# A change to a kernel

A Trainium2 kernel in Tile for eight cores. Each change is traced through the code before it is run; then its result is given, and at the end why.

## The inputs

From the reference program:

~~~python
kernel_name = 'mk_seq_preln_d1_jaxref_r4_07a966'
~~~

The reference program's inputs, by name, type and shape, before any split over the cores:

~~~text
L0_attn_x: bfloat16 [4, 512, 512]
L0_attn_Wq: bfloat16 [512, 512]
L0_attn_bq: bfloat16 [512]
L0_attn_Bq: bfloat16 [16, 512]
L0_attn_Aq: bfloat16 [512, 16]
L0_attn_Wk: bfloat16 [512, 512]
L0_attn_bk: bfloat16 [512]
L0_attn_Bk: bfloat16 [16, 512]
L0_attn_Ak: bfloat16 [512, 16]
L0_attn_Wv: bfloat16 [512, 512]
L0_attn_bv: bfloat16 [512]
L0_attn_Bv: bfloat16 [16, 512]
L0_attn_Av: bfloat16 [512, 16]
L0_attn_Wo: bfloat16 [512, 512]
L0_attn_bo: bfloat16 [512]
L0_attn_Bo: bfloat16 [16, 512]
L0_attn_Ao: bfloat16 [512, 16]
L0_ffn_w_gate: bfloat16 [512, 2048]
L0_ffn_w_up: bfloat16 [512, 2048]
L0_ffn_w_down: bfloat16 [2048, 512]
~~~

## The kernel

This version passes the check below.

~~~python
from concourse import mybir
import concourse.bass as bass
from concourse.libnrt import PhysicalAddress, get_dma_mask_from_physical
from concourse.replica_groups import logical_to_physical_core_id
from concourse.masks import make_identity
BF = mybir.dt.bfloat16
F32 = mybir.dt.float32
ALU = mybir.AluOpType
ACTF = mybir.ActivationFunctionType
AX = mybir.AxisListType
Pool = mybir.EngineType.Pool
def input_shard_spec():
    s = {"L0_attn_x": (("core_a", "core_b"), None, None)}
    for n in "qkv":
        s["L0_attn_W" + n] = ("hbm", None)
        s["L0_attn_A" + n] = ("hbm", None)
        s["L0_attn_b" + n] = ("hbm",)
    return s
def _peer(arm, r):
    base = arm.logical - arm.logical % 8
    phys = logical_to_physical_core_id(base + r, arm.node_id_4)
    pa = PhysicalAddress.from_phys(phys, node_id=arm.node_id_4)
    return pa, get_dma_mask_from_physical(arm.pa.phys, phys)
def kernel(tc, ins, outs):
    nc = tc.nc
    out = outs[0]
    g = lambda n: ins["L0_attn_" + n]
    PE, DVE, ACT, GP, SP = nc.tensor, nc.vector, nc.scalar, nc.gpsimd, nc.sync
    SCALE = 32 ** -0.5
    U32 = mybir.dt.uint32
    U16 = mybir.dt.uint16
    with tc.sbuf_pool(name="c", bufs=1) as cp, tc.sbuf_pool(name="w", bufs=2) as wp, tc.psum_pool(name="ps", bufs=1) as pp:
        T = lambda shape, name, dt=BF: cp.tile(shape, dt, name=name)
        psA = lambda shape, name, dt=F32: pp.tile(shape, dt, name=name, tag="A", bufs=2)
        psS = lambda shape, name, dt=F32: pp.tile(shape, dt, name=name, tag="S", bufs=2)
        psV = lambda shape, name, dt=F32: pp.tile(shape, dt, name=name, tag="V", bufs=2)
        wn = T([128, 3, 2, 512], "wn")
        xnat = T([128, 4, 512], "xnat")
        bnat = T([96, 512], "bnat")
        bon = T([16, 512], "bon")
        boT = T([128, 4, 16], "boT")
        anat = T([128, 3, 2, 16], "anat")
        bcol = T([128, 3, 2, 1], "bcol")
        won = T([128, 4, 512], "won")
        aon = T([128, 4, 16], "aon")
        aoT = T([33, 512], "aoT")
        rcv = T([128, 2, 256], "rcv")
        every = T([128, 8, 2, 512], "every")
        ident = T([128, 128], "ident")
        ones = T([128, 512], "ones")
        neg1 = T([128, 128], "neg1")
        ax = T([128, 3, 2, 128], "ax")
        stt = T([128, 4, 32], "stt")
        toT = T([33, 256], "toT")
        mcs = [T([128, 128], "mc%d" % i) for i in range(3)]
        zero = lambda eng, ap: eng.memset(ap.bitcast(U32), 0)
        DVE.memset(ones[:], 1.0)
        zero(DVE, bnat[:])
        make_identity(nc, ident[:])
        GP.memset(neg1[:], -1.0)
        half = T([128, 4, 2], "half", F32)
        GP.memset(half[:, :, 0:1], -0.5)
        GP.memset(half[:, :, 1:2], 0.5)
        epst = T([128, 1], "epst", F32)
        GP.memset(epst[:], 1e-5)
        zero(GP, ax[:])
        zero(GP, stt[:])
        for m in mcs:
            zero(GP, m[:])
        zero(GP, rcv[:])
        zero(GP, every[:])
        zero(GP, aoT[0:32, :])
        zero(GP, toT[0:32, :])
        GP.memset(toT[32:33, :], 1.0)
        pid = SP.partition_id()
        h = pid % 2
        ACT.dma_start(out=wn[:, 0], in_=g("Wq")[:, :].rearrange("(t p) d -> p t d", p=128))
        xr = g("x")[0]
        SP.dma_start(out=xnat[:, 0:2], in_=xr[bass.ds((1 - h) * 256, 256), :].rearrange("(t p) d -> p t d", p=128))
        SP.dma_start(out=xnat[:, 2:4], in_=xr[bass.ds(h * 256, 256), :].rearrange("(t p) d -> p t d", p=128))
        for i, n in enumerate("qkv"):
            SP.dma_start(out=bnat[(0, 16, 64)[i]:(0, 16, 64)[i] + 16, :], in_=g("B" + n)[:, :])
        SP.dma_start(out=wn[:, 1], in_=g("Wk")[:, :].rearrange("(t p) d -> p t d", p=128))
        for i, n in enumerate("qkv"):
            SP.dma_start(out=anat[:, i], in_=g("A" + n)[:, :].rearrange("(t p) r -> p t r", p=128))
        SP.dma_start(out=wn[:, 2], in_=g("Wv")[:, :].rearrange("(t p) d -> p t d", p=128))
        for i, n in enumerate("qkv"):
            SP.dma_start(out=bcol[:, i], in_=g("b" + n)[:].rearrange("(t p o) -> p t o", p=128, o=1))
        SP.dma_start(out=bon[:, 0:256], in_=g("Bo")[:, bass.ds(h * 256, 256)])
        SP.dma_start(out=bon[:, 256:512], in_=g("Bo")[:, bass.ds((1 - h) * 256, 256)])
        wov = g("Wo")
        SP.dma_start(out=won[:, :, 0:256], in_=wov[:, bass.ds(h * 256, 256)].rearrange("(t p) d -> p t d", p=128))
        SP.dma_start(out=won[:, :, 256:512], in_=wov[:, bass.ds((1 - h) * 256, 256)].rearrange("(t p) d -> p t d", p=128))
        SP.dma_start(out=aon[:], in_=g("Ao")[:, :].rearrange("(t p) r -> p t r", p=128))
        SP.dma_start(out=aoT[32:33, :], in_=g("bo")[:].rearrange("(o d) -> o d", o=1))
        wg = T([128, 4, 2048], "wg")
        wu = T([128, 4, 2048], "wu")
        wd = T([128, 4, 4, 512], "wd")
        wgv = ins["L0_ffn_w_gate"][:, :].rearrange("(t p) i -> p t i", p=128)
        wuv = ins["L0_ffn_w_up"][:, :].rearrange("(t p) i -> p t i", p=128)
        wdv = ins["L0_ffn_w_down"][:, :].rearrange("(b p a) d -> p b a d", p=128, a=4)
        for c in range(2):
            SP.dma_start(out=wg[:, :, c * 1024:(c + 1) * 1024], in_=wgv[:, :, c * 1024:(c + 1) * 1024])
            SP.dma_start(out=wu[:, :, c * 1024:(c + 1) * 1024], in_=wuv[:, :, c * 1024:(c + 1) * 1024])
            SP.dma_start(out=wd[:, 2 * c:2 * c + 2], in_=wdv[:, 2 * c:2 * c + 2])
        ACT.preload_act_table_set("natural_log_exp_and_others")
        with tc.collective(replica_groups=[list(range(8))], shared_outs=[every[:], rcv[:]], sems=3) as cc, tc.manual_schedule(engines={mybir.EngineType.PE, mybir.EngineType.Activation, mybir.EngineType.DVE}):
            p = psV([128, 512], "warm")
            for i in range(6):
                PE.matmul(p[:], ones[:, 0:128], ones[:], start=True, stop=True)
            wT = T([128, 4, 768], "wT")
            def wtr(i, eng):
                p = (psV if i == 2 else psS)([128, 4, 256], "wtp", BF)
                for ot in range(2):
                    for dt in range(4):
                        PE.transpose(p[:, dt, ot * 128:ot * 128 + 128], wn[:, i, ot, dt * 128:dt * 128 + 128], ident[:])
                eng(wT[:, :, i * 256:(i + 1) * 256], p[:])
            xT = T([128, 4, 512], "xT")
            st6 = T([128, 4, 6], "st6", F32)
            mv = T([128, 4, 2], "mv", F32)
            wtr(0, ACT.copy)
            def xtr(c):
                xp = psA([128, 4, 256], "xtp", BF)
                for t in (2 * c, 2 * c + 1):
                    for dt in range(4):
                        PE.transpose(xp[:, dt, (t % 2) * 128:(t % 2) * 128 + 128], xnat[:, t, dt * 128:dt * 128 + 128], ident[:])
                    DVE.bn_stats(st6[:, t], xnat[:, t])
                for t in (2 * c, 2 * c + 1):
                    DVE.bn_aggr(mv[:, t], st6[:, t])
                ACT.copy(xT[:, :, c * 256:c * 256 + 256], xp[:])
            xtr(0)
            bT = T([128, 4, 96], "bT")
            p = psV([128, 4, 96], "btp", BF)
            for dt in range(4):
                PE.transpose(p[:, dt], bnat[:, dt * 128:dt * 128 + 128], ident[0:96, 0:96])
            ACT.copy(bT[:], p[:])
            xtr(1)
            wtr(1, DVE.tensor_copy)
            rs = T([128, 4, 2], "rs", F32)
            lnv = T([128, 4, 1], "lnv", F32)
            rhl = T([128, 4, 2], "rhl")
            ACT.activation(lnv[:], mv[:, :, 1:2], ACTF.Ln, bias=epst[:])
            rstd, std = rs[:, :, 0:1], rs[:, :, 1:2]
            ACT.activation(rstd, lnv[:], ACTF.Exp, scale=-0.5)
            ACT.activation(std, lnv[:], ACTF.Exp, scale=0.5)
            wtr(2, ACT.copy)
            DVE.tensor_copy(stt[:, :, 0:2], mv[:, :, 0:1].to_broadcast([128, 4, 2]))
            DVE.tensor_tensor(stt[:, :, 2:4], mv[:, :, 0:1].to_broadcast([128, 4, 2]), stt[:, :, 0:2], ALU.subtract)
            DVE.tensor_copy(rhl[:, :, 0:1], rstd)
            DVE.tensor_tensor(rhl[:, :, 1:2], rstd, rhl[:, :, 0:1], ALU.subtract)
            DVE.tensor_copy(stt[:, :, 4:5], std)
            DVE.tensor_tensor(stt[:, :, 5:6], std, stt[:, :, 4:5], ALU.subtract)
            lt = T([128, 512], "lt")
            lp = psA([128, 512], "ltp")
            qT = T([128, 2, 512], "qT")
            kT = T([128, 2, 512], "kT")
            v = T([128, 4, 256], "v")
            axT = T([128, 768], "axT")
            pj = {}
            def pmain(hg, i, ps):
                p = pj[hg, i] = ps([128, 512], "qkp")
                c0 = i * 256 + hg * 128
                def mm(dt):
                    PE.matmul(p[:], wT[:, dt, c0:c0 + 128], xT[:, dt], start=(dt == 0), stop=False)
                return [lambda dt=dt: mm(dt) for dt in range(4)]
            def pfin(hg, i):
                p = pj[hg, i]
                c0 = i * 256 + hg * 128
                PE.matmul(p[:], axT[:, c0:c0 + 128], lt[:], start=False, stop=True)
                DVE.tensor_tensor((qT, kT)[i][:, hg], p[:], rbc[:], ALU.mult)
            def vproj(t):
                p = psV([128, 256], "vp")
                for dt in range(4):
                    PE.matmul(p[:], xT[:, dt, t * 128:t * 128 + 128], wT[:, dt, 512:768], start=(dt == 0), stop=False)
                PE.matmul(p[:], lt[:, t * 128:t * 128 + 128], axT[:, 512:768], start=False, stop=True)
                ACT.activation(v[:, t], p[:], ACTF.Copy, scale=rs[:, t, 0:1])
            bw = psV([128, 112], "bw")
            def wsums(p, c, i):
                for ot in range(2):
                    for dt in range(4):
                        c0 = i * 256 + ot * 128
                        PE.matmul(p[:, c + ot:c + ot + 1], wT[:, dt, c0:c0 + 128], ones[:, 0:1], start=(dt == 0), stop=(dt == 3))
            wsums(bw, 96, 0)
            for dt in range(4):
                PE.matmul(bw[:, 0:96], ones[:, 0:128], bT[:, dt], start=(dt == 0), stop=(dt == 3))
            for dt in range(2):
                PE.matmul(lp[0:96, :], bT[:, dt], xT[:, dt], start=(dt == 0), stop=False)
            wsums(bw, 98, 1)
            for dt in range(2, 4):
                PE.matmul(lp[0:96, :], bT[:, dt], xT[:, dt], start=False, stop=(dt == 3))
            wsums(bw, 100, 2)
            for t in range(4):
                PE.matmul(lp[96:128, t * 128:t * 128 + 128], stt[:, t], ident[:], start=True, stop=True, tile_position=(0, 96))
            ACT.copy(lt[:], lp[:])
            p = psV([128, 512], "rbp")
            for t in range(4):
                for e in range(2):
                    PE.matmul(p[:, t * 128:t * 128 + 128], rhl[:, t, e:e + 1].to_broadcast([128, 128]), ident[:], start=(e == 0), stop=(e == 1))
            rbc = T([128, 512], "rbc", F32)
            ACT.copy(rbc[:], p[:])
            for f in pmain(0, 0, psS):
                f()
            ab = T([128, 3, 2, 16], "ab", F32)
            abs_ = T([128, 3, 2], "abs_", F32)
            wsn = T([128, 3, 2, 1], "wsn", F32)
            DVE.tensor_tensor(ab[:, 0:2], anat[:, 0:2], bw[:, 0:32].rearrange("p (w o r) -> p w o r", w=2, o=1).to_broadcast([128, 2, 2, 16]), ALU.mult)
            DVE.tensor_tensor(ab[:, 2:3], anat[:, 2:3], bw[:, 64:80].rearrange("p (w o r) -> p w o r", w=1, o=1).to_broadcast([128, 1, 2, 16]), ALU.mult)
            DVE.tensor_reduce(abs_[:], ab[:], AX.X, ALU.add)
            for w, r in ((0, 0), (1, 16), (0, 32), (1, 48), (2, 64)):
                GP.tensor_scalar(ax[:, w, :, r:r + 16], anat[:, w], 0.5, 0.0, ALU.mult, ALU.add)
            GP.tensor_copy(ax[:, :, :, 100:102], bcol[:].to_broadcast([128, 3, 2, 2]))
            def axstep(n, w0, w1, wsp):
                w = slice(w0, w1)
                if n == 0:
                    DVE.scalar_tensor_tensor(wsn[:, w, :, 0], abs_[:, w], -0.5, wsp.rearrange("p (w o) -> p w o", o=2), ALU.mult, ALU.subtract)
                elif n == 1:
                    DVE.tensor_copy(ax[:, w, :, 96:97], wsn[:, w])
                elif n == 2:
                    DVE.tensor_tensor(ax[:, w, :, 97:98], wsn[:, w], ax[:, w, :, 96:97], ALU.subtract)
                elif n == 3:
                    DVE.tensor_copy(ax[:, w, :, 98:100], ax[:, w, :, 96:98])
                else:
                    p = psV([128, (w1 - w0) * 256], "axp", BF)
                    for i in range(w0, w1):
                        for ot in range(2):
                            c0 = (i - w0) * 256 + ot * 128
                            PE.transpose(p[:, c0:c0 + 128], ax[:, i, ot], ident[:])
                    ACT.copy(axT[:, w0 * 256:w1 * 256], p[:])
            for n in range(5):
                axstep(n, 0, 3, bw[:, 96:102])
            DVE.tensor_tensor(lt[32:64, :], lp[0:32, :], lt[0:32, :], ALU.subtract)
            for f in pmain(0, 1, psS):
                f()
            pfin(0, 0)
            pfin(0, 1)
            snd = T([128, 2, 256], "snd")
            own = T([128, 2, 256], "own")
            UN = [(0, 0), (1, 0), (0, 1), (1, 1), (2, 0), (2, 1), (3, 0), (3, 1)]
            st = {}
            def S(u, j):
                qt, hg = UN[u]
                s = psS([128, 512], "s")
                r = slice(32 * j, 32 * j + 32)
                PE.matmul(s[:], qT[r, hg, qt * 128:qt * 128 + 128], kT[r, hg, :], start=True, stop=True)
                DVE.tensor_reduce(mcs[u % 3][:, 32 * j:32 * j + 1], s[:], AX.X, ALU.max)
            def mx(u, nf):
                mf = psV([128, 512], "mf")
                for i in range(nf):
                    PE.matmul(mf[:, 128:512], ones[:, 0:128], ones[:, 0:384], start=True, stop=True)
                mp = mf[:, 0:64].bitcast(BF)
                PE.transpose(mp, mcs[u % 3][:], ident[:])
                st[u, "m"] = wp.tile([128, 1, 128], BF, name="mT", bufs=3)
                ACT.copy(st[u, "m"][:, 0], mp)
            def fill(n):
                mf = psV([128, 512], "mf")
                for i in range(n):
                    PE.matmul(mf[:, 128:512], ones[:, 0:128], ones[:, 0:384], start=True, stop=True)
            def ST(u, pr, extra):
                qt, hg = UN[u]
                a = psA([128, 2, 4, 128], "a")
                m = st[u, "m"]
                for e in range(2):
                    j = 2 * pr + e
                    PE.matmul(a[:, e], neg1[32 * j:32 * j + 1, :], m[32 * j:32 * j + 1].to_broadcast([1, 4, 128]), start=True, stop=False, skip_group_check=True)
                if extra:
                    extra.pop(0)()
                if len(extra) == 2:
                    extra.pop(0)()
                for kt in range(4):
                    for e in range(2):
                        j = 2 * pr + e
                        r = slice(32 * j, 32 * j + 32)
                        PE.matmul(a[:, e, kt], kT[r, hg, kt * 128:kt * 128 + 128], qT[r, hg, qt * 128:qt * 128 + 128], start=False, stop=(kt == 3), skip_group_check=True)
                    if kt == 1 and extra:
                        extra.pop(0)()
                while extra:
                    extra.pop(0)()
                P = wp.tile([128, 2, 4, 128], BF, name="P", bufs=4)
                st[u, pr] = P
                ACT.activation(P[:], a[:], ACTF.Exp, scale=SCALE)
            def PV(u):
                qt, hg = UN[u]
                ov = psV([128, 2, 128], "ov")
                for kt in range(4):
                    for j in range(4):
                        r = slice(32 * j, 32 * j + 32)
                        c0 = hg * 128 + 32 * j
                        PE.matmul(ov[r, 0], v[:, kt, c0:c0 + 32], st[u, j // 2][:, j % 2, kt], start=(kt == 0), stop=(kt == 3), tile_position=(0, 32 * j), skip_group_check=True)
                    for j in range(4):
                        r = slice(32 * j, 32 * j + 32)
                        PE.matmul(ov[r, 1], ones[:, 0:32], st[u, j // 2][:, j % 2, kt], start=False, stop=(kt == 3), tile_position=(0, 32 * j), skip_group_check=True)
                ls = wp.tile([128, 128], F32, name="ls")
                rc = wp.tile([128, 128], F32, name="rc")
                ACT.activation(ls[:], ov[:, 1], ACTF.Ln)
                ACT.activation(rc[:], ls[:], ACTF.Exp, scale=-1.0)
                st[u, "o"] = ov, rc
            def PVmul(u):
                qt, hg = UN[u]
                ov, rc = st[u, "o"]
                dst = (snd, own)[qt // 2]
                DVE.tensor_tensor(dst[:, hg, (qt % 2) * 128:(qt % 2) * 128 + 128], ov[:, 0], rc[:], ALU.mult)
            woT = T([128, 4, 512], "woT")
            def wotr(c):
                p = psV([128, 2, 512], "wop", BF)
                for dd in range(2):
                    for ot in range(4):
                        dt = 2 * c + dd
                        PE.transpose(p[:, dd, ot * 128:ot * 128 + 128], won[:, ot, dt * 128:dt * 128 + 128], ident[:])
                ACT.copy(woT[:, 2 * c:2 * c + 2], p[:])
            def aotr():
                p = psV([16, 512], "aop", BF)
                for ot in range(4):
                    PE.transpose(p[:, ot * 128:ot * 128 + 128], aon[:, ot], ident[:])
                ACT.activation(aoT[0:16, :], p[:], ACTF.Copy, scale=0.5)
                p = psV([128, 4, 16], "bop", BF)
                for dt in range(4):
                    PE.transpose(p[:, dt], bon[:, dt * 128:dt * 128 + 128], ident[0:16, 0:16])
                ACT.copy(boT[:], p[:])
            src = lambda dt: own[:, dt] if dt < 2 else rcv[:, dt - 2]
            x1 = T([128, 2, 512], "x1", F32)
            xn2 = T([128, 2, 512], "xn2")
            x2T = T([128, 4, 256], "x2T")
            s2 = T([128, 2, 6], "s2", F32)
            mv2 = T([128, 2, 2], "mv2", F32)
            r2 = T([128, 2, 1], "r2", F32)
            def oproj(t):
                tk = slice(t * 128, t * 128 + 128)
                p = psV([16, 128], "top")
                for dt in range(4):
                    PE.matmul(p[:], boT[:, dt], src(dt)[:, tk], start=(dt == 0), stop=(dt == 3))
                ACT.copy(toT[0:16, tk], p[:])
                p = psS([128, 512], "op")
                for dt in range(4):
                    PE.matmul(p[:], src(dt)[:, tk], woT[:, dt], start=(dt == 0), stop=False)
                PE.matmul(p[:], toT[:, tk], aoT[:], start=False, stop=True)
                DVE.tensor_tensor(x1[:, t], p[:], xnat[:, 2 + t], ALU.add)
                DVE.bn_stats(s2[:, t], x1[:, t])
                DVE.bn_aggr(mv2[:, t], s2[:, t])
                GP.tensor_scalar(r2[:, t], mv2[:, t, 1:2], 1e-5, 0.0, ALU.add, ALU.add)
                GP.tensor_tensor(r2[:, t], r2[:, t], half[:, 0, 0:1], ALU.pow)
                DVE.tensor_scalar(xn2[:, t], x1[:, t], mv2[:, t, 0:1], r2[:, t], ALU.subtract, ALU.mult)
            def x2tr(t):
                tk = slice(t * 128, t * 128 + 128)
                p = psV([128, 4, 128], "x2p", BF)
                for dt in range(4):
                    PE.transpose(p[:, dt], xn2[:, t, dt * 128:dt * 128 + 128], ident[:])
                DVE.tensor_copy(x2T[:, :, tk], p[:])
            hs = T([128, 2, 4, 4, 128], "hs")
            pdl = {}
            def gu(t, b):
                tk = slice(t * 128, t * 128 + 128)
                pd = psA([128, 2, 4, 128], "pd")
                for i, w in enumerate((wg, wu)):
                    for a in range(4):
                        for dt in range(4):
                            PE.matmul(pd[:, i, a], w[:, dt, b * 512 + a:b * 512 + 512:4], x2T[:, dt, tk], start=(dt == 0), stop=(dt == 3))
                pdl[t, b] = pd
            def gv(t, b):
                pd = pdl[t, b]
                W = lambda n, k: wp.tile([128, k, 128], BF, name=n)
                sg, hh, ha, mk, hi, lo, th = W("sg", 4), W("hh", 4), W("ha", 4), W("mk", 4), W("hi", 2), W("lo", 2), W("th", 2)
                ACT.activation(sg[:], pd[:, 0], ACTF.Silu)
                if (t, b) == (1, 3):
                    sel()
                DVE.tensor_tensor(hh[:], sg[:], pd[:, 1], ALU.mult)
                if (t, b) == (1, 3):
                    DVE.tensor_scalar(ha[:].bitcast(U16), hh[:].bitcast(U16), 0x7FFF, None, ALU.bitwise_and)
                else:
                    ACT.activation(ha[:], hh[:], ACTF.Abs)
                    sel()
                pend.append((t, b, hh, ha, mk, hi, lo, th))
                if (t, b) == (1, 3):
                    sel()
            pend = []
            def sel():
                if not pend:
                    return
                t, b, hh, ha, mk, hi, lo, th = pend.pop(0)
                DVE.tensor_tensor(hi[:], ha[:, 0:2], ha[:, 2:4], ALU.max)
                DVE.tensor_tensor(lo[:], ha[:, 0:2], ha[:, 2:4], ALU.min)
                DVE.tensor_tensor(th[:, 0], hi[:, 0], hi[:, 1], ALU.min)
                DVE.tensor_tensor(th[:, 1], lo[:, 0], lo[:, 1], ALU.max)
                DVE.tensor_tensor(th[:, 0], th[:, 0], th[:, 1], ALU.max)
                DVE.tensor_tensor(mk[:], ha[:], th[:, 0:1].to_broadcast([128, 4, 128]), ALU.is_ge)
                DVE.tensor_tensor(hs[:, t, b], hh[:], mk[:], ALU.mult)
            mine = T([128, 2, 512], "mine")
            ov_ = out[:, :, :].rearrange("b l d -> (b l) d").rearrange("(r t p) d -> p r t d", r=8, p=128)
            def down(t, b):
                if b == 0:
                    st["d", t] = psS([128, 512], "dp")
                p = st["d", t]
                for a in range(4):
                    PE.matmul(p[:], hs[:, t, b, a], wd[:, b, a], start=(b == 0 and a == 0), stop=(b == 3 and a == 3))
                if b < 3:
                    return
                DVE.tensor_tensor(mine[:, t], p[:], x1[:, t], ALU.add)
                for arm in tc.SwitchCoreId([Pool]):
                    r = arm.logical % 8
                    if r:
                        pa, mask = _peer(arm, 0)
                        cc.remote_dma(every[:, r, t], mine[:, t], remote_sem=cc.sems[1 + t], pid=pa.pnc, routing_id=pa.rid, dma_engine_mask=mask)
                    else:
                        tot = 0
                        for q in range(1, 8):
                            phys = logical_to_physical_core_id(arm.logical - arm.logical % 8 + q, arm.node_id_4)
                            tot += get_dma_mask_from_physical(phys, arm.pa.phys).bit_count()
                        cc.wait_inc(cc.sems[1 + t], tot, acquire=[every[:, :, t]])
                SP.dma_start(out=ov_[:, 0, t], in_=mine[:, t])
                SP.dma_start(out=ov_[:, 1:4, t], in_=every[:, 1:4, t])
                (ACT if t else SP).dma_start(out=ov_[:, 4:8, t], in_=every[:, 4:8, t])
            f = pmain(1, 0, psA)
            for x in f:
                x()
            S(0, 0)
            S(0, 1)
            wotr(0)
            S(0, 2)
            pfin(1, 0)
            f = pmain(1, 1, psA)
            f[0]()
            f[1]()
            S(0, 3)
            f[2]()
            f[3]()
            S(1, 2)
            mx(0, 0)
            S(1, 3)
            pfin(1, 1)
            ST(0, 0, [])
            vproj(0)
            S(1, 0)
            vproj(1)
            S(1, 1)
            ST(0, 1, [lambda: S(2, 2)])
            vproj(2)
            S(2, 3)
            vproj(3)
            mx(1, 0)
            S(2, 0)
            wotr(1)
            S(2, 1)
            for u in range(1, 8):
                ST(u, 0, [lambda j=j: S(u + 2, j) for j in (2, 3)] if u < 6 else [])
                if u < 7:
                    mx(u + 1, 3)
                else:
                    fill(3)
                PV(u - 1)
                ST(u, 1, ([lambda: S(u + 2, 0)] if u < 6 else []) + [lambda: PVmul(u - 1)] + ([lambda: S(u + 2, 1)] if u < 6 else []))
                if u == 4:
                    aotr()
                if u == 4:
                    for arm in tc.SwitchCoreId([Pool]):
                        r = arm.logical % 8
                        pa, mask = _peer(arm, r ^ 1)
                        cc.remote_dma(rcv[:], snd[:], remote_sem=cc.sems[0], pid=pa.pnc, routing_id=pa.rid, dma_engine_mask=mask)
                        cc.wait_inc(cc.sems[0], mask.bit_count(), acquire=[rcv[:]])
                if u == 6:
                    oproj(0)
            x2tr(0)
            PV(7)
            PVmul(7)
            gu(0, 0)
            oproj(1)
            gv(0, 0)
            gu(0, 1)
            gv(0, 1)
            gu(0, 2)
            gv(0, 2)
            x2tr(1)
            gu(0, 3)
            gv(0, 3)
            down(0, 0)
            gu(1, 0)
            gv(1, 0)
            down(0, 1)
            gu(1, 1)
            gv(1, 1)
            down(0, 2)
            gu(1, 2)
            gv(1, 2)
            down(0, 3)
            gu(1, 3)
            gv(1, 3)
            for b in range(4):
                down(1, b)
~~~

## The check

Each version is built for the chip and then run in the instruction-level simulator with its race detector on. The run must end, and the outputs must be finite and agree with the reference within bounds. A version can fail by a data race, a semaphore race, a deadlock, NaN or inf, wrong values, a read of memory that it has not written, or a refusal by the build. The simulator fills memory that was never written with NaN and refuses most reads of bytes that still belong to an earlier tile. Tile gives a tile its slot at its first write; tiles of one tag take their slots in the order in which the code first writes them, while other ready work may be reordered; a deadlock over slots is found when the kernel is built.

## Change 1, to the kernel above

~~~diff
--- before.py
+++ after.py
@@ -27,6 +27,8 @@
     g = lambda n: ins["L0_attn_" + n]
     PE, DVE, ACT, GP, SP = nc.tensor, nc.vector, nc.scalar, nc.gpsimd, nc.sync
     SCALE = 32 ** -0.5
+    SHIFT = 72.0
+    LO, HI = 1e-35, 2e31
     U32 = mybir.dt.uint32
     U16 = mybir.dt.uint16
     with tc.sbuf_pool(name="c", bufs=1) as cp, tc.sbuf_pool(name="w", bufs=2) as wp, tc.psum_pool(name="ps", bufs=1) as pp:
@@ -63,6 +65,12 @@
         GP.memset(half[:, :, 1:2], 0.5)
         epst = T([128, 1], "epst", F32)
         GP.memset(epst[:], 1e-5)
+        shf = T([128, 1], "shf", F32)
+        GP.memset(shf[:], -SHIFT)
+        okt = T([128, 8, 128], "okt")
+        dev = T([128, 8, 128], "dev")
+        mR, PR, rR = T([128, 1, 128], "mR"), T([128, 4, 4, 128], "PR"), T([128, 128], "rR", F32)
+        flag = T([1, 2], "flag", mybir.dt.int32)
         zero(GP, ax[:])
         zero(GP, stt[:])
         for m in mcs:
@@ -237,12 +245,48 @@
             own = T([128, 2, 256], "own")
             UN = [(0, 0), (1, 0), (0, 1), (1, 1), (2, 0), (2, 1), (3, 0), (3, 1)]
             st = {}
-            def S(u, j):
+            def S(u, jp):
                 qt, hg = UN[u]
-                s = psS([128, 512], "s")
-                r = slice(32 * j, 32 * j + 32)
-                PE.matmul(s[:], qT[r, hg, qt * 128:qt * 128 + 128], kT[r, hg, :], start=True, stop=True)
-                DVE.tensor_reduce(mcs[u % 3][:, 32 * j:32 * j + 1], s[:], AX.X, ALU.max)
+                s = psS([128, 2, 256], "s")
+                for e in range(2):
+                    j = 2 * jp + e
+                    r = slice(32 * j, 32 * j + 32)
+                    PE.matmul(s[:, e], qT[r, hg, qt * 128:qt * 128 + 128], kT[r, hg, 0:512:2], start=True, stop=True)
+                DVE.tensor_reduce(mcs[u % 3][:, 64 * jp:64 * jp + 64:32], s[:], AX.X, ALU.max)
+            def redo(u):
+                qt, hg = UN[u]
+                tq = slice(qt * 128, qt * 128 + 128)
+                mc = mcs[u % 3]
+                for j in range(4):
+                    r = slice(32 * j, 32 * j + 32)
+                    s = psS([128, 512], "s")
+                    PE.matmul(s[:], qT[r, hg, tq], kT[r, hg, :], start=True, stop=True)
+                    DVE.tensor_reduce(mc[:, 32 * j:32 * j + 1], s[:], AX.X, ALU.max)
+                mp = psS([128, 128], "mp", BF)
+                PE.transpose(mp[:], mc[:], ident[:])
+                m = mR
+                ACT.copy(m[:, 0], mp[:])
+                ov = psV([128, 2, 128], "ov")
+                for j in range(4):
+                    r = slice(32 * j, 32 * j + 32)
+                    a = psS([128, 4, 128], "a1")
+                    PE.matmul(a[:], neg1[32 * j:32 * j + 1, :], m[32 * j:32 * j + 1].to_broadcast([1, 4, 128]), start=True, stop=False, skip_group_check=True)
+                    for kt in range(4):
+                        PE.matmul(a[:, kt], kT[r, hg, kt * 128:kt * 128 + 128], qT[r, hg, tq], start=False, stop=(kt == 3), skip_group_check=True)
+                    ACT.activation(PR[:, j], a[:], ACTF.Exp, scale=SCALE)
+                for e in range(2):
+                    for kt in range(4):
+                        for j in range(4):
+                            w = ones[:, 0:32] if e else v[:, kt, hg * 128 + 32 * j:hg * 128 + 32 * j + 32]
+                            PE.matmul(ov[32 * j:32 * j + 32, e], w, PR[:, j, kt], start=(kt == 0 and e == 0), stop=(kt == 3), tile_position=(0, 32 * j), skip_group_check=True)
+                rc = rR
+                DVE.reciprocal(rc[:], ov[:, 1])
+                DVE.tensor_tensor((snd, own)[qt // 2][:, hg, (qt % 2) * 128:(qt % 2) * 128 + 128], ov[:, 0], rc[:], ALU.mult)
+            def count(c):
+                DVE.tensor_scalar(okt[:, 4 * c:4 * c + 4], dev[:, 4 * c:4 * c + 4], 0.0, None, ALU.is_equal)
+                p = psS([1, 512], "cnt")
+                PE.matmul(p[:], ones[:, 0:1], okt[:, 4 * c:4 * c + 4], start=True, stop=True)
+                DVE.tensor_reduce(flag[:, c:c + 1], p[:], AX.X, ALU.min)
             def mx(u, nf):
                 mf = psV([128, 512], "mf")
                 for i in range(nf):
@@ -277,7 +321,7 @@
                     extra.pop(0)()
                 P = wp.tile([128, 2, 4, 128], BF, name="P", bufs=4)
                 st[u, pr] = P
-                ACT.activation(P[:], a[:], ACTF.Exp, scale=SCALE)
+                ACT.activation(P[:], a[:], ACTF.Exp, scale=SCALE, bias=shf[:])
             def PV(u):
                 qt, hg = UN[u]
                 ov = psV([128, 2, 128], "ov")
@@ -289,10 +333,11 @@
                     for j in range(4):
                         r = slice(32 * j, 32 * j + 32)
                         PE.matmul(ov[r, 1], ones[:, 0:32], st[u, j // 2][:, j % 2, kt], start=False, stop=(kt == 3), tile_position=(0, 32 * j), skip_group_check=True)
-                ls = wp.tile([128, 128], F32, name="ls")
                 rc = wp.tile([128, 128], F32, name="rc")
-                ACT.activation(ls[:], ov[:, 1], ACTF.Ln)
-                ACT.activation(rc[:], ls[:], ACTF.Exp, scale=-1.0)
+                DVE.reciprocal(rc[:], ov[:, 1])
+                rk = wp.tile([128, 128], F32, name="rk")
+                GP.tensor_scalar(rk[:], rc[:], LO, HI, ALU.max, ALU.min)
+                GP.tensor_tensor(dev[:, u], rk[:], rc[:], ALU.subtract)
                 st[u, "o"] = ov, rc
             def PVmul(u):
                 qt, hg = UN[u]
@@ -349,7 +394,7 @@
             pdl = {}
             def gu(t, b):
                 tk = slice(t * 128, t * 128 + 128)
-                pd = psA([128, 2, 4, 128], "pd")
+                pd = pdl[t, b] if (t, b) in pdl else psA([128, 2, 4, 128], "pd")
                 for i, w in enumerate((wg, wu)):
                     for a in range(4):
                         for dt in range(4):
@@ -414,53 +459,57 @@
             S(0, 0)
             S(0, 1)
             wotr(0)
-            S(0, 2)
             pfin(1, 0)
-            f = pmain(1, 1, psA)
-            f[0]()
-            f[1]()
-            S(0, 3)
-            f[2]()
-            f[3]()
-            S(1, 2)
+            for x in pmain(1, 1, psA):
+                x()
             mx(0, 0)
-            S(1, 3)
             pfin(1, 1)
+            S(1, 0)
             ST(0, 0, [])
             vproj(0)
-            S(1, 0)
+            S(1, 1)
             vproj(1)
-            S(1, 1)
-            ST(0, 1, [lambda: S(2, 2)])
+            ST(0, 1, [])
+            mx(1, 0)
             vproj(2)
-            S(2, 3)
+            S(2, 0)
             vproj(3)
-            mx(1, 0)
-            S(2, 0)
+            S(2, 1)
             wotr(1)
-            S(2, 1)
+            E4 = [mybir.EngineType.PE, mybir.EngineType.Activation, mybir.EngineType.DVE, Pool]
             for u in range(1, 8):
-                ST(u, 0, [lambda j=j: S(u + 2, j) for j in (2, 3)] if u < 6 else [])
+                ST(u, 0, [lambda: S(u + 2, 0)] if u < 6 else [])
                 if u < 7:
-                    mx(u + 1, 3)
-                else:
-                    fill(3)
+                    mx(u + 1, 0)
                 PV(u - 1)
-                ST(u, 1, ([lambda: S(u + 2, 0)] if u < 6 else []) + [lambda: PVmul(u - 1)] + ([lambda: S(u + 2, 1)] if u < 6 else []))
+                PVmul(u - 1)
+                ST(u, 1, [lambda: S(u + 2, 1)] if u < 6 else [])
                 if u == 4:
                     aotr()
-                if u == 4:
+                if u == 5:
+                    count(0)
+                    bad = nc.values_load(flag[:, 0:1], engines=E4[:3], min_val=0, max_val=128)
+                    with tc.If(bad < 128):
+                        for q in range(4):
+                            redo(q)
                     for arm in tc.SwitchCoreId([Pool]):
                         r = arm.logical % 8
                         pa, mask = _peer(arm, r ^ 1)
                         cc.remote_dma(rcv[:], snd[:], remote_sem=cc.sems[0], pid=pa.pnc, routing_id=pa.rid, dma_engine_mask=mask)
                         cc.wait_inc(cc.sems[0], mask.bit_count(), acquire=[rcv[:]])
-                if u == 6:
-                    oproj(0)
-            x2tr(0)
             PV(7)
             PVmul(7)
+            oproj(0)
+            count(1)
+            x2tr(0)
             gu(0, 0)
+            bad = nc.values_load(flag[:, 1:2], engines=E4, min_val=0, max_val=128)
+            with tc.If(bad < 128):
+                for q in range(4, 8):
+                    redo(q)
+                oproj(0)
+                x2tr(0)
+                gu(0, 0)
             oproj(1)
             gv(0, 0)
             gu(0, 1)
~~~

### Trace

1. The hunks, in order.
 - Constants SHIFT, LO and HI are added.
 - New SBUF tiles: `shf`, `okt`, `dev`, `mR`, `PR`, `rR`, `flag`. `shf` is memset by GP.
 - `S(u, jp)` now handles two heads in one PSUM tile `s` [128, 2, 256], tag S, with keys `0:512:2`. It writes two columns of `mcs[u % 3]`.
 - New `redo(u)` uses tags S and V, `mR`, `PR`, `rR`, and rewrites `snd`/`own`. New `count(c)` uses tag S and writes `flag`.
 - `ST`'s Exp gains `bias=shf[:]`.
 - `PV` replaces Ln/Exp by a DVE reciprocal, and GP writes `rk` and `dev`.
 - `gu` reuses `pdl[t, b]` if it is present.
 - The schedule is reordered, with two `values_load`/`tc.If` blocks, one of them before the send on `cc.sems[0]`.

2. Space and first writers. Added bytes per partition: `okt` 2048, `dev` 2048, `mR` 256, `PR` 4096, `rR` 512, and two small tiles, about 9 KiB. `rk` takes what `ls` gave up. The large tiles (`every`, `wg`, `wu`, `wd` at 16 KiB each, `hs` 8 KiB and the rest) come to about 160 KiB with the work pool, far below the limit. `shf` is written before `ST`. `dev[:, u]` is written in `PV(u)`. `count(0)` reads units 0 to 3 after `PV(4)`, and `count(1)` reads units 4 to 7 after `PV(7)`. Every read has its writer.

3. PSUM slots. Tag A holds two-bank tiles times 2, which is 4 banks. Tags S and V take 2 banks each, 8 in all. The new `s` is 2 * 256 * 4 = 2048 bytes, exactly one bank. `redo`'s tiles fit one bank each. `pmain(1, 0)` and `pmain(1, 1)` take the two A slots. `pfin(1, 0)` is written before `ST(0, 0)` needs the first slot back, and `pfin(1, 1)` before `ST(0, 1)`. No slot cycle appears.

4. `S`, run by hand. For u = 0, jp = 0:
 - e = 0: `r` is partitions 0 to 31, `qT[r, ...]` by `kT[r, hg, 0:512:2]`, output `s[:, 0]`, partitions 0 to 127, bytes 0 to 1023 of the bank.
 - e = 1: `r` is partitions 32 to 63, output `s[:, 1]`, the same 128 partitions, bytes 1024 to 2047 of the same bank.
 For jp = 1 the rows are 64 to 95 and 96 to 127, again into one bank. The last call, `S(7, 1)`, has the same form. The reduction gives [128, 2] into columns 64jp and 64jp + 32, so the shapes agree.
 The `start=True` of the second matmul clears bits of the whole bank, but each group is one matmul, so no partial sum is lost.

5. Can the two matmuls of step 4 overlap? K = 32 at start partitions 0 and 32 puts them in row tiles 0 and 32 of the array. The Trainium skill's page on TensorE says that matmuls in distinct row groups run concurrently, with starts about 4 ns apart. Each streams 256 columns, so both are writing at once, into all four quadrants of one bank. The Trainium skill's PSUM page says that different row tiles cannot access one PSUM bank at the same time, that software must prevent it, and that such writes raise `PSUM_COLLISION` or give wrong sums.

6. Does anything order them? Both instructions sit back to back in `for e in range(2):` with no other instruction between. Both are on PE, so Tile supplies queue order only and no semaphore between them, and queue order is not enough across row tiles. `DVE.tensor_reduce` comes after both and separates nothing between them. Disjoint columns do not help, since both writes cover the same quadrants of one bank. The suspicion stands.

7. Comparison with the lines before the change. The old `S` used one [128, 512] tile, hence one bank, per head j. In `ST`, tile `a` is [128, 2, 4, 128] fp32, 4096 bytes, so e = 0 and e = 1 fall into separate banks although they also alternate row tiles. The merged `s` is what brings two row tiles into one bank. `redo` has one bank per j for both `s` and `a1`, so it does not add the fault. `PV`'s four tiles are column tiles on disjoint quadrants with K = 128, which may share a bank.

8. `redo` and `mcs`. `count(0)` runs at u = 5, when `mcs[1]` already holds the maxima of unit 7 from `S(7, 0)` and `S(7, 1)`. `redo(1)` would overwrite them before `mx(7)` at u = 6. Does that spoil values? The maximum is only a subtracted shift that cancels in the division, and an out-of-range sum is flagged by `count(1)` and redone. This closes on values.

9. Shift and range. With the exact maximum included, the sum is near e^-72 = 5.4e-32 or more and its reciprocal is at most about 1.9e31, below HI. A missed maximum raises the sum; a reciprocal below LO makes `dev` nonzero. bf16 holds e^-72 as a normal number. The ones-matmul of `okt` gives 128 per column when all pass, and the minimum goes to an int32 `flag`.

10. The conditional blocks. The first uses PE, ACT and DVE, matching `E4[:3]`. The second calls `oproj`, which also uses GP, and loads all four engines. `gu(0, 0)` inside writes the existing `pd`, each group beginning with `start=True`. The send of `snd` follows the first block in the code. GP touches only SBUF in `rk` and `dev`. No failure follows from the printed lines here.

11. Weighing. The conditional parts may or may not run, and nothing found there fails. The merged `S` runs from the first unit on every schedule, and its two row-tile writes to one bank have nothing between them. The forecast is a PSUM bank conflict between the two matmuls of `S`, met at `S(0, 0)`.

Verdict before the run: it fails with a data race (chance of passing: 16 in 100).

### Result

The version failed with a data race.

~~~text
concourse.bass_interp.WorkerRaceCondition: Worker process crashed during simulation: 1 (exit code 1), 2 (exit code 1), 3 (exit code 1), 4 (exit code 1), 5 (exit code 1), 6 (exit code 1), 7 (exit code 1), 8 (exit code 1)
Worker 1 raised bass_rust.PsumBankConflict: PSUM bank conflict (core 0): PE WRITE(s_389) and the earlier PE WRITE(s_389) both use PSUM bank 2, partitions 0-31, and nothing orders them: the earlier instruction is PE instruction #230 and engine PE is only synchronized with PE instructions through #220. PSUM collision: two Tensor Engine matmuls from different row tiles (stationary operands at SBUF partitions 0 and 32, tiling mode 32x128) write the same PSUM bank quadrant (partitions 0-127 and 0-127) without ordering. The PE array runs different row tiles of one tiling mode concurrently; on trn2 t [cut]
Prior Instruction I-390 :  PE Matmult wait:S[DVE_88]>=27 out=[dt.float32@s_389_set:[[512, 128], [1, 256]]] in=[dt.bfloat16@kT_282_set:[[1024, 32], [2, 256]], dt.bfloat16@qT_281_set:[[1024, 32], [1, 128]]] start_tensor_calc=True stop_tensor_calc=True tile_size=(32, 128) tile_position=(0, 0) ldweights=False  layer=timed_kernel
Current Instruction I-391 :  PE Matmult out=[dt.float32@s_389_set+256:[[512, 128], [1, 256]]] in=[dt.bfloat16@kT_282_set+32768:[[1024, 32], [2, 256]], dt.bfloat16@qT_281_set+32768:[[1024, 32], [1, 128]]] start_tensor_calc=True stop_tensor_calc=True tile_size=(32, 128) tile_position=(32, 0) ldweights=False  update:S[PE_88]+=6 layer=timed_kernel
Prior Instruction Traceback:
File "kernel.py", line 459, in kernel
S(0, 0)
File "kernel.py", line 254, in S
PE.matmul(s[:, e], qT[r, hg, qt * 128:qt * 128 + 128], kT[r, hg, 0:512:2], start=True, stop=True)
~~~

## Trying a fix

Steps 4 to 6 found it: #230 (I-390) writes `s_389` from row tile 0, I-391 writes `s_389+256` from row tile 32, both in bank 2, and PE is synchronized only through #220. Each head's maximum needs its own bank; `redo` already has that.

~~~diff
--- before.py
+++ after.py
@@ -248,10 +248,10 @@
             def S(u, jp):
                 qt, hg = UN[u]
-                s = psS([128, 2, 256], "s")
                 for e in range(2):
                     j = 2 * jp + e
                     r = slice(32 * j, 32 * j + 32)
-                    PE.matmul(s[:, e], qT[r, hg, qt * 128:qt * 128 + 128], kT[r, hg, 0:512:2], start=True, stop=True)
-                DVE.tensor_reduce(mcs[u % 3][:, 64 * jp:64 * jp + 64:32], s[:], AX.X, ALU.max)
+                    s = psS([128, 256], "s")
+                    PE.matmul(s[:], qT[r, hg, qt * 128:qt * 128 + 128], kT[r, hg, 0:512:2], start=True, stop=True)
+                    DVE.tensor_reduce(mcs[u % 3][:, 32 * j:32 * j + 1], s[:], AX.X, ALU.max)
             def redo(u):
                 qt, hg = UN[u]
~~~

Each head now writes its own S tile, so neighbouring row tiles use two banks, and a bank is taken again only after its `tensor_reduce`. Half the keys are still sampled. PSUM stays at 8 banks, and every S tile is released by the reduction that follows it, so no slot cycle is expected. The conditional blocks, `values_load` and the send after the first block have not yet been reached by a run; they are the remaining risk. Chance of passing: 71 in 100.

The patched version produced NaN or inf.

~~~text
concourse.bass_interp.WorkerFailure: Worker process crashed during simulation: 1 (exit code 1), 2 (exit code 1), 5 (exit code 1)
Worker 1 raised bass_rust.NonfiniteError: dt.float32@a_2356_set:[[1024, 128], [1, 1024]]_acted has 211 nonfinite elements, 0.160980224609375%
(The other workers' errors are in this exception's `raised`, and on stderr.)
~~~

### A second try, on top of the first

The first fault is gone; one it hid shows. Worker 1 found 211 nonfinite elements in the Exp output of `a_2356`, an `ST` tile. Counting on from `s_389` puts that tile after `redo`'s first block, so in unit 6 or 7. Unit 6's shift is copied by `mx(6)` before the block; unit 7's by `mx(7)` after it. `S(7, 0)` and `S(7, 1)` have filled `mcs[1]`, and `redo(1)`, through `mc = mcs[u % 3]`, overwrites it with unit 1's maxima. Likely the block was taken: `m` is bf16, and rounding it up can push a reciprocal near 1.9e31 past HI. A foreign shift can then overflow Exp, which is refused before `count(1)` can flag it; step 8 missed this. `redo` needs a zeroed scratch tile of its own, serving every unit.

~~~diff
--- before.py
+++ after.py
@@ -55,5 +55,5 @@
         stt = T([128, 4, 32], "stt")
         toT = T([33, 256], "toT")
-        mcs = [T([128, 128], "mc%d" % i) for i in range(3)]
+        mcs = [T([128, 128], "mc%d" % i) for i in range(4)]
         zero = lambda eng, ap: eng.memset(ap.bitcast(U32), 0)
         DVE.memset(ones[:], 1.0)
@@ -257,5 +257,5 @@
                 qt, hg = UN[u]
                 tq = slice(qt * 128, qt * 128 + 128)
-                mc = mcs[u % 3]
+                mc = mcs[3]
                 for j in range(4):
                     r = slice(32 * j, 32 * j + 32)
~~~

The fourth tile costs 256 bytes per partition and is zeroed by the same loop, so the transpose in `redo` reads only written bytes. `S` and `mx` never index it, so unit 7 keeps its own maxima. The risk is that the message rests on the sampling itself: a key left out by `0:512:2` that lies about 160 above the scaled sampled maximum overflows Exp too, and this patch would not help there. The conditional paths may also hide more. Chance of passing: 57 in 100.

The patched version passed the check.

The run confirms that `redo`'s write of `mcs[u % 3]` was the second fault: only that index changed, and the zeroed tile added for it serves nothing else, so the branch had run. Why the flag tripped stays a reading; no run tested bf16 rounding past HI alone. Both patches cure their faults, at the price of one reduction per head instead of one per pair. "Each head's maximum needs its own bank" is too strong: matmuls on the same rows `r` may share one. The patched version was not run on a chip.

## Why change 1 failed

First fault: the Trainium skill's PSUM page says that different row tiles may not access one bank at the same time, and leaves the ordering to software. Before the change each head's tile `s` filled a bank, which kept neighbouring heads apart. A chip would be harmed too: that page reports error 1004 at 4 or more fp32 columns per matmul, and here there are 256.

Second fault: a maximum that a later `mx` still has to copy is live, and a repair branch may not reuse its buffer. A shift cancels in the division only while Exp stays finite. With another unit's shift, `scale * a - 72` can pass the fp32 limit of Exp, near 88.7, and the check refuses the infinity where it arises. By the code an infinite sum gives a reciprocal of 0, which GP raises to LO, so `dev` is nonzero and `count(1)` would call for a redo; no run shows whether a chip recovers that way. Before the change there was no `redo`, so only `S(u, j)` wrote unit u's columns before `mx(u)` read them.

The trace in hindsight. For the first fault step 6 decided it: only queue order stands between the two matmuls, after step 4 fixed the single bank and step 5 the row tiles.

Step 8 saw the overwrite, since 7 % 3 = 1, but closed it too early: cancelling in the division does not help once Exp has overflowed, and the flag is read only after the infinity has been refused. Step 9 left out that `m` is bf16: 1.86e31 is only about 7 % below HI, so a shift rounded up by more than about 0.07 after scaling can trip the flag where a single key dominates. Step 9 also trusted the flag to catch every missed maximum, but a key more than about 160 above the scaled sampled one overflows Exp, which the check refuses first; the last patch leaves that limit in place. Step 10's "No failure follows" and step 11's "nothing found there fails" rested on step 8.

The last two runs differ only in the tile that `redo` writes and in the allocation and zeroing of that tile, and a change there can matter only where the first conditional block is taken. They therefore show that it was taken, and with step 8's buffer that it spoiled unit 7. The patched version passed with `redo` on `mcs[3]`. The runs do not show whether the second block was taken.

To carry over. When a change merges per-head matmuls with K = 32 into one PSUM tile, check whether matmuls of one tiling mode whose operands start at different partitions 0/32/64/96 now share a bank and quadrant with neither a wait nor an explicit drain between them; disjoint columns and PE queue order do not protect them. When it adds a rarely taken repair branch, assume that the branch runs and check every buffer it writes for a value that later code still reads.
